# Embedding gather, pairwise field products and a two-layer MLP with sigmoid

A Trainium2 kernel in raw Bass, and a series of changes to it. Each change is traced through the code, then its result is given.

Eight tiles of 128 rows are processed: the GPSIMD queue gathers embedding rows into the two halves of `z`, and the tensor engine transposes them into PSUM. The scalar engine writes the rounded part to `x_hi` and the vector engine the remainder to `x_lo`; the weights are split the same way into `w_hi` and `w_lo`. For each tile `pair_u` and `pair_v` feed the pair products, whose results are copied into `gram`, transposed into `square`, added into `tail` and transposed again as the last rows of the first-layer input. The first layer runs as a list of turns, and `PLAN` places the transposes, pair work and tail work between or within turns, so the tensor, scalar and vector engines walk one `ORDER`. Counting semaphores order the accesses, including dependences between two instructions of the same engine.

## The inputs

The reference program's inputs, by name, type and shape:

~~~text
r_x_dense: float32 [1024, 13]
r_x_sparse: int32 [1024, 26]
L0_rec_emb_tables: float32 [26, 6250, 64]
L0_rec_w1: float32 [2002, 2002]
L0_rec_b1: float32 [2002]
L0_rec_w2: float32 [2002, 1]
L0_rec_b2: float32 [1]
~~~

## The kernel

This version passes the check below.

~~~python
import concourse.bass as bass
from concourse import mybir
from contextlib import ExitStack
def product_interaction_mlp_kernel(nc, x_dense, x_sparse, emb, w1, b1, w2, b2, out):
    fp32 = mybir.dt.float32
    f32r = mybir.dt.float32r
    i32 = mybir.dt.int32
    ALU = mybir.AluOpType
    ACT = mybir.ActivationFunctionType
    AX = mybir.AxisListType
    P = 128
    BATCH, DENSE = x_dense.shape
    FIELDS, VOCAB, K = emb.shape
    HID = w1.shape[0]
    TILES = BATCH // P
    GROUP = 2
    PAIRS = FIELDS * (FIELDS - 1) // 2
    FP = FIELDS // 2
    TAIL = PAIRS + DENSE + 1
    TT = -(-TAIL // P)
    KT = FP + TT
    FIRST_PAIRS = (TT - 1) * P - DENSE - 1
    FULL = (TT - 1) * P
    HEAD = 64
    REST = PAIRS - FIRST_PAIRS - HEAD
    LOW_X = HEAD + REST
    LOW_W = slice(96, 96 + REST)
    SECOND = HEAD + 3 * REST
    PAIR_ROWS = HID - PAIRS
    HALVES = 2
    CW = [502, 500]
    HW = sum(CW)
    HSTEP = HID - HW
    CHUNKS = 4
    COL = [h * HSTEP + o for h in range(HALVES) for o in (0, CW[0])]
    WIDTH = CW * HALVES
    WIDE = 3
    EARLY_PAIRS = 2
    JOINT = [[((0,), 0, 1), ((1,), 0, 1)] + [((0, 1), k, 1) for k in range(1, FP)],
             [((2, 3), k, min(2, FP - k)) for k in range(0, FP, 2)]]
    RUNS = [[(1, [0], [0]), (0, [0], [0]), (1, [0], [1]), (0, [0], [1])]]
    RUNS += [[(1, [k], [0, 1]), (0, [k], [0, 1])] for k in (1, 2, 3)]
    RUNS += [[(0, [k], [0, 1]), (1, [k], [0, 1]), (1, [k + 1], [0, 1]), (0, [k + 1], [0, 1])] for k in (4, 6, 8)]
    RUNS += [[(0, [10], [0, 1]), (1, [10], [0, 1]), (1, [11, 12], [0, 1]), (0, [11, 12], [0, 1])]]
    CLOSE = 2
    BATCHES = [(0, 3), (3, 4), (7, 4), (11, FP - 11)]
    PARTS_OF = [(0, 7), (7, FP - 7)]
    QUAD = 32
    SIDES = 4
    APART = P // SIDES
    GB = 8
    GBANKS = APART // GB
    WARM_UP = 36
    XS = 4
    LEAD = 4
    TAIL_AFTER = {(1, 0, 9): [(0, 1)], (1, 0, 10): [(0, 0)], (2, 0, 4): [(1, 0)]}
    TURN, PIECES_OF, BATCH_OF = [], [], {}
    def add_turn(pair, h, ks, kind, tiles=None, pieces_of=None):
        TURN.append((ks, [3, 2] if h and pair == 0 else [2 * h, 2 * h + 1],
                     [GROUP * pair + b for b in (range(GROUP) if tiles is None else tiles)], kind))
        PIECES_OF.append(len(TURN) - 1 if pieces_of is None else pieces_of)
    for q, turns in enumerate(RUNS):
        for h, ks, tiles in turns:
            BATCH_OF[len(TURN)] = q
            add_turn(0, h, ks, "Z", tiles, len(TURN) - 2 if q == 0 and tiles == [1] else None)
    for pair in range(1, TILES // GROUP):
        for h in range(HALVES):
            split = pair == 1 and h == 0
            last = FP if split else KT
            for ks in [[k] for k in range(last - CLOSE)] + [list(range(last - CLOSE, last))]:
                add_turn(pair, h, ks, "Z" if split else "F")
                for tail_of in TAIL_AFTER.get((pair, h, ks[-1]), []):
                    add_turn(tail_of[0], tail_of[1], list(range(FP, KT)), "E")
    TURNS = len(TURN)
    PIECE = [(u, k) for u in range(TURNS) if PIECES_OF[u] == u for k in TURN[u][0]]
    PIECES = len(PIECE)
    FIRST_PIECE = [PIECE.index((PIECES_OF[u], TURN[u][0][0])) for u in range(TURNS)]
    FREE_AFTER = [max(v for v in range(TURNS) if PIECES_OF[v] == u) + 1 for u, _ in PIECE]
    LOADS = [(m, i) for m in range(PIECES) for i in range(2 if PIECE[m][1] == KT - 1 else 1)]
    FIRST_LOAD = [LOADS.index((m, 0)) for m in range(PIECES)] + [len(LOADS)]
    def sum_in(u, t, c):
        kind = TURN[u][3]
        if kind == "Z" and c == WIDE:
            return ("C", t, BATCH_OF[u])
        return (kind, t, c)
    def sums_of(u):
        _, cs, tiles, kind = TURN[u]
        return [sum_in(u, t, c) for c in cs for t in tiles]
    LAST_OF, FIRST_OF = {}, {}
    for u in range(TURNS):
        for s in sums_of(u):
            LAST_OF[s] = u
            FIRST_OF.setdefault(s, u)
    CLOSED = [s for u in range(TURNS) for s in sums_of(u) if LAST_OF[s] == u]
    SUMS = [s for s in CLOSED if s[0] in "EF"]
    ZSUMS = [s for s in CLOSED if s[0] == "Z" or s[0] == "C" and s[2] == 0]
    ADDED = [s for s in CLOSED if s[0] == "E" or s[0] == "C" and s[2] > 0]
    SIGNALLED = [s for s in CLOSED if s != sums_of(LAST_OF[s])[-1]]
    def kept(t, c):
        return GROUP * c + t % GROUP
    PLAN = {
        ('J', 0): [-0.8, 1.0, 2.1, 5.1, 6.1, 8.9, 10.6, 13.1, 14.6, 17.1, 18.6, 20.1, 20.9, 22.4],
        ('J', 1): [25.3, 25.8, 28.6, 29.9, 33.1, 35.0, 37.4],
        ('O', 0): [15.5, 23.8],
        ('G', 0): [24.7, 24.9, 25.5, 26.2],
        ('R', 0): [28.3],
        ('X', 0): [33.4],
        ('O', 1): [28.1, 29.8],
        ('G', 1): [31.6, 31.7, 31.7, 32.5],
        ('R', 1): [33.4],
        ('X', 1): [35.2],
        ('O', 2): [35.8, 38.3],
        ('G', 2): [40.4, 41.0, 41.2, 42.5],
        ('R', 2): [44.8],
        ('X', 2): [50.7],
        ('O', 3): [44.7, 45.2],
        ('G', 3): [48.2, 48.3, 49.5, 49.6],
        ('R', 3): [50.3],
        ('X', 3): [52.2],
        ('T', 4): [51.2, 51.6, 52.8, 54.2],
        ('O', 4): [53.8, 54.8],
        ('G', 4): [56.1, 56.3, 56.8, 56.9],
        ('R', 4): [58.3],
        ('X', 4): [66.5],
        ('T', 5): [53.5, 54.0, 54.1, 56.0],
        ('O', 5): [60.1, 60.5],
        ('G', 5): [63.9, 64.4, 64.5, 65.5],
        ('R', 5): [65.9],
        ('X', 5): [67.2],
        ('T', 6): [77.4, 77.9, 81.6, 82.0],
        ('O', 6): [86.3, 87.2],
        ('G', 6): [88.7, 88.7, 88.8, 89.1],
        ('R', 6): [90.5],
        ('X', 6): [93.5],
        ('T', 7): [73.6, 73.8, 77.5, 80.1],
        ('O', 7): [91.0, 92.4],
        ('G', 7): [94.7, 95.4, 95.7, 95.7],
        ('R', 7): [96.4],
        ('X', 7): [97.5],
    }
    WARM = []
    KINDS = "JTOGRXW"
    plan = [(int(10 * u + 0.5), KINDS.index(kind), t, q, kind)
            for (kind, t), places in PLAN.items() for q, u in enumerate(places)]
    plan += [(int(10 * u + 0.5), KINDS.index("W"), i, n, "W") for i, (u, n) in enumerate(WARM)]
    EARLY, LATE, WITHIN = {}, {}, {}
    for u, _, t, q, kind in sorted(plan):
        (EARLY if u % 10 < 5 else LATE).setdefault(u // 10, []).append((kind, t, q))
        if u % 10 >= 8:
            WITHIN.setdefault(u // 10 + 1, []).append((kind, t, q))
    FIRST = -1
    ORDER = [e for u in range(FIRST, TURNS) for e in EARLY.get(u, []) + LATE.get(u, [])]
    UNIT = {e: u for u in range(FIRST, TURNS) for e in EARLY.get(u, []) + LATE.get(u, [])}
    def count(kinds, event):
        return sum(e[0] in kinds for e in ORDER[:ORDER.index(event) + 1])
    def between(u):
        return [e for e in EARLY.get(u, []) + LATE.get(u, []) if e not in WITHIN.get(u + 1, [])]
    BANKS = 8
    SEATS = [[] for _ in range(BANKS)]
    SEAT = {}
    def sit(who, b):
        for n in (b, b + 1) if who[0] == "G" else (b,):
            SEATS[n].append(who)
        SEAT[who] = b
    wide_turns = len(BATCH_OF)
    seen = {}
    for u in range(FIRST, TURNS):
        sides = [6, 7] if u < wide_turns else [4, 5, 6, 7]
        here = [s for s in sums_of(u) if FIRST_OF[s] == u] if u >= 0 else []
        for who in here + WITHIN.get(u, []) + between(u):
            kind, t, c = who
            if kind in "OR":
                continue
            if kind == "Z":
                b = GROUP * c + t % GROUP
            elif kind == "F":
                b = GROUP * (c % 2) + t % GROUP
            elif kind == "G":
                b = min(sides[::2], key=lambda n: max(seen.get(n, n - BANKS), seen.get(n + 1, n + 1 - BANKS)))
                seen[b + 1] = len(SEAT) + 1
            else:
                b = min(sides, key=lambda n: seen.get(n, n - BANKS))
            sit(who, b)
            seen[b] = len(SEAT)
    def seated_before(who):
        out = []
        for seats in SEATS:
            n = seats.index(who) if who in seats else 0
            if n and seats[n - 1] not in out:
                out.append(seats[n - 1])
        return out
    def slices_of(event):
        kind, t, q = event
        if kind == "J":
            tiles, first, n = JOINT[t][q]
            return [(b, k) for b in tiles for k in range(first, first + n)]
        first, n = BATCHES[q]
        return [(t, k) for k in range(first, first + n)]
    def slices_event(t, k):
        if t < GROUP * EARLY_PAIRS:
            return next(("J", t // GROUP, q) for q, (tiles, first, n) in enumerate(JOINT[t // GROUP])
                        if t in tiles and first <= k < first + n)
        return next(("T", t, q) for q, (first, n) in enumerate(BATCHES) if first <= k < first + n)
    def placed(q, s):
        quad = (APART * s + GB * q) // QUAD
        m0 = GB * q % QUAD
        return slice(QUAD * quad, QUAD * (quad + 1)), slice(m0, m0 + GB)
    SPL = 6
    RAW = 4
    def turns_before(m):
        return FREE_AFTER[m - SPL] if m >= SPL else 0
    def by_act(t):
        return (0, 1, 2) if t < 4 else (0, 2)
    def act_banks(t, q):
        return sum(len(by_act(b)) for b in range(t)) + sum(g <= q for g in by_act(t))
    def dve_banks(t, q):
        return GBANKS * t + q + 1 - act_banks(t, q)
    ACT_COPIES = (0, 1, 2, 3)
    two = "p a s f b -> p f (a s) b"
    sorted_rows = "p (a s b) -> p s a b"
    emb_rows = emb.rearrange("f v k -> (f v) k")
    def row_of(i):
        return sum(FIELDS - 1 - m for m in range(i))
    with ExitStack() as ctx:
        def sb(name, shape, dt):
            return ctx.enter_context(nc.sbuf_tensor(name, shape, dt))
        def sem(name):
            return ctx.enter_context(nc.semaphore(name))
        idx = sb("idx", [P, TILES, FIELDS], i32)
        ident = sb("ident", [P, P], fp32)
        dense = sb("dense", [P, TILES, DENSE], fp32)
        w2b = sb("w2b", [P, HALVES, HW], fp32)
        b2b = sb("b2b", [TILES, 1], fp32)
        z = sb("z", [P, 2, FIELDS * K], fp32)
        x_hi = sb("x_hi", [P, XS, KT, P], f32r)
        x_lo = sb("x_lo", [P, XS, KT, P], f32r)
        pair_u = sb("pair_u", [P, APART // 2, SIDES, QUAD, 2], f32r)
        pair_v = sb("pair_v", [P, APART // 2, SIDES, QUAD, 2], f32r)
        gram = sb("gram", [P, QUAD, FIELDS], fp32)
        square = sb("square", [P, FIELDS, QUAD], fp32)
        wrap = gram[:].bitcast(i32).rearrange("p (t m) f -> p t (m f)", t=QUAD)[:, 0:TILES, :]
        base = square[:].bitcast(i32).rearrange("p f m -> p (f m)").rearrange("p (t f) -> p t f", f=FIELDS)[:, 0:TILES, :]
        tail = sb("tail", [P, (TT + 1) * P], fp32)
        tail_head = tail[:, FULL:FULL + 3 * HEAD].rearrange("p (c h) -> p c h", c=3)
        tail_rest = tail[:, FULL + 3 * HEAD:FULL + 3 * HEAD + 3 * REST].rearrange("p (c r) -> p c r", c=3)
        w_raw = sb("w_raw", [P, RAW, HW], fp32)
        w_hi = sb("w_hi", [P, SPL, HW], f32r)
        w_lo = sb("w_lo", [P, SPL, HW], f32r)
        zpart = sb("zpart", [P, GROUP * CHUNKS, CW[0]], fp32)
        weighed = sb("weighed", [P, CW[0]], mybir.dt.bfloat16)
        parts = sb("parts", [P, TILES * CHUNKS], fp32)
        logits = sb("logits", [P, TILES], fp32)
        y = sb("y", [TILES, P], fp32)
        early = sb("early", [P, 1], fp32)
        ps = ctx.enter_context(nc.psum_tensor("ps", [P, BANKS, 512], fp32))
        idx_in = sem("idx_in")
        idx_rest = sem("idx_rest")
        dense_in = sem("dense_in")
        w2_in = sem("w2_in")
        b2_in = sem("b2_in")
        w_in = [sem(f"w_in{j}") for j in range(RAW)]
        base_done = sem("base_done")
        ident_zero = sem("ident_zero")
        ident_done = sem("ident_done")
        idx_step = sem("idx_step")
        idx_done = sem("idx_done")
        w2_zero = sem("w2_zero")
        gathered_j = [[sem(f"gathered_j{p}_{q}") for q in range(len(JOINT[p]))] for p in range(EARLY_PAIRS)]
        gathered = [[sem(f"gathered{z}_{q}") for q in range(len(BATCHES))] for z in range(2)]
        transposed = sem("transposed")
        x_hi_done = sem("x_hi_done")
        x_lo_done = sem("x_lo_done")
        pairs_act = sem("pairs_act")
        pairs_dve = sem("pairs_dve")
        gram_made = sem("gram_made")
        gram_act = sem("gram_act")
        gram_dve = sem("gram_dve")
        pad_zero = sem("pad_zero")
        turned = sem("turned")
        tail_done = sem("tail_done")
        w_hi_done = sem("w_hi_done")
        w_lo_done = sem("w_lo_done")
        w_used = sem("w_used")
        sum_made = sem("sum_made")
        zpart_done = sem("zpart_done")
        added = sem("added")
        weighed_done = sem("weighed_done")
        sum_done = sem("sum_done")
        y_made = sem("y_made")
        y_done = sem("y_done")
        out_done = sem("out_done")
        block = ctx.enter_context(nc.Block())
        def ahead(u):
            return [m for m in range(2, PIECES) if max(PIECE[m][0] - LEAD, turns_before(m) - 1, 0) == u]
        def bank(event):
            return ps[:, SEAT[event], :]
        def transfers(n):
            m, i = LOADS[n]
            return {FP: 4, KT - 1: 7 if i else 2}.get(PIECE[m][1], 1)
        def wanted(t, q, s):
            b = SEAT[("G", t, q)]
            of = ps[QUAD * s:QUAD * (s + 1), b:b + 2, :].rearrange("p n (m c) -> p (n m) c", c=P)
            of = of[:, :, QUAD * s:QUAD * (s + 1)].rearrange("p m (r k) -> p m r k", r=2)
            rows, at = placed(q, s)
            return gram[rows, at, :].rearrange("p m (k r) -> p m r k", r=2), of[:, :, :, 0:FP]
        def raw_count(m):
            return 16 * sum(transfers(i) for i in range(m % RAW, m + 1, RAW))
        def raw(n):
            return w_raw[0:SECOND if LOADS[n][1] else P, n % RAW, :]
        def high_of(n):
            m, i = LOADS[n]
            return w_lo[0:SECOND, m % SPL, :] if i else w_hi[:, m % SPL, :]
        def sum_ended(engine, s):
            if s in SIGNALLED:
                engine.wait_ge(sum_made, SIGNALLED.index(s) + 1)
            else:
                engine.wait_ge(w_used, LAST_OF[s] + 1)
        @block.sync
        def _(sp):
            by_tile = x_sparse.rearrange("(t p) f -> p t f", p=P)
            sp.dma_start(idx[:, 0:GROUP, :], by_tile[:, 0:GROUP, :]).then_inc(idx_in, 16)
            def load(n):
                (m, i), slot = LOADS[n], n % RAW
                u, k = PIECE[m]
                lo = min(COL[c] for c in TURN[u][1])
                cols = slice(lo, lo + HW)
                if n >= RAW:
                    sp.wait_ge(w_lo_done, n - RAW + 1)
                def put(at, first, count):
                    sp.dma_start(w_raw[at:at + count, slot, :], w1[first:first + count, cols]).then_inc(w_in[slot], 16)
                if k < FP:
                    put(0, DENSE + P * k, P)
                elif k == FP:
                    put(0, 0, DENSE)
                    sp.dma_start(w_raw[DENSE:DENSE + 1, slot, :], b1[cols].unsqueeze(0)).then_inc(w_in[slot], 16)
                    n = P - DENSE - 1
                    put(DENSE + 1, PAIR_ROWS, n // 16 * 16)
                    put(DENSE + 1 + n // 16 * 16, PAIR_ROWS + n // 16 * 16, n % 16)
                elif k < KT - 1:
                    put(0, PAIR_ROWS + P * (k - FP) - DENSE - 1, P)
                else:
                    put(0, PAIR_ROWS + FIRST_PAIRS, HEAD)
                    if i == 0:
                        put(HEAD, PAIR_ROWS + FIRST_PAIRS, HEAD)
                    else:
                        for c in range(3):
                            at = HEAD + REST * c
                            put(at, HID - REST, 16)
                            put(at + 16, HID - REST + 16, REST - 16)
            load(0)
            sp.dma_start(idx[:, GROUP:TILES, :], by_tile[:, GROUP:TILES, :]).then_inc(idx_rest, 16)
            for n in range(1, 6):
                load(n)
            for n in range(6, len(LOADS)):
                if n == 26:
                    sp.wait_ge(w2_zero, 1)
                    for h in range(HALVES):
                        o = 2 if h else 0
                        sp.dma_start(w2b[:, h, o:HW],
                                     w2[h * HSTEP + o:h * HSTEP + HW, :].rearrange("n o -> o n")
                                     .broadcast_to([P, HW - o])).then_inc(w2_in, 16)
                    sp.dma_start(b2b[:], b2.unsqueeze(0).broadcast_to([TILES, 1])).then_inc(b2_in, 16)
                if n == 14:
                    for b in range(2):
                        for s in range(SIDES):
                            sp.dma_start(dense[APART * s + b:APART * (s + 1):2, :, :],
                                         x_dense.rearrange("(t a s b) d -> s b a t d", a=APART // 2, s=SIDES, b=2)[s, b]
                                         ).then_inc(dense_in, 16)
                load(n)
            sp.wait_ge(y_done, 1)
            sp.dma_start(out.rearrange("(t p) o -> t (p o)", p=P), y[:]).then_inc(out_done, 16)
            sp.wait_ge(out_done, 16)
        @block.gpsimd
        def _(pool):
            nc.gpsimd.iota(base[:], pattern=[[0, TILES], [VOCAB, FIELDS]], base=0,
                           channel_multiplier=0).then_inc(base_done, 1)
            nc.gpsimd.memset(ident[:], 0.0).then_inc(ident_zero, 1)
            pool.wait_ge(ident_zero, 1)
            nc.gpsimd.affine_select(out=ident[:], in_=ident[:], compare_op=ALU.not_equal, fill=1.0, base=0,
                                    pattern=[[-1, P]], channel_multiplier=1).then_inc(ident_done, 1)
            def gather(t, k, done):
                for f in (2 * k, 2 * k + 1):
                    pool.indirect_dma_start(
                        out=z[:, t % 2, K * f:K * (f + 1)], out_offset=None, in_=emb_rows,
                        in_offset=bass.IndirectOffsetOnAxis(ap=idx[:, t, f:f + 1], axis=0),
                    ).then_inc(done, 16)
            pool.wait_ge(idx_done, 1)
            for pair in range(EARLY_PAIRS):
                if pair == 1:
                    pool.wait_ge(idx_done, 2)
                for q, (tiles, first, n) in enumerate(JOINT[pair]):
                    if pair:
                        pool.wait_ge(transposed, count("JTX", slices_event(tiles[-1] - GROUP, first + n - 1)))
                    for k in range(first, first + n):
                        for t in tiles:
                            gather(t, k, gathered_j[pair][q])
            for t in range(GROUP * EARLY_PAIRS, TILES):
                for q, (first, n) in enumerate(BATCHES):
                    pool.wait_ge(transposed, count("JTX", slices_event(t - GROUP, first + n - 1)))
                    for k in range(first, first + n):
                        gather(t, k, gathered[t % 2][q])
        @block.tensor
        def _(pe):
            def bank_free(who):
                for before in seated_before(who):
                    kind, t, q = before
                    if kind == "G" and q in by_act(t):
                        pe.wait_ge(gram_act, act_banks(t, q))
                    elif kind == "G":
                        pe.wait_ge(gram_dve, dve_banks(t, q))
                    elif kind in "JTX":
                        pe.wait_ge(x_lo_done, count("JTX", before))
                    elif kind == "Z" or kind == "C" and q == 0:
                        pe.wait_ge(zpart_done, ZSUMS.index(before) + 1)
                    elif kind in "CE":
                        pe.wait_ge(added, ADDED.index(before) + 1)
                    elif kind == "F":
                        pe.wait_ge(weighed_done, SUMS.index(before) + 1)
            def keep_warm(t, n):
                bank_free(("W", t, n))
                for _ in range(n):
                    nc.tensor.matmul(bank(("W", t, n))[:, 0:P], ident[:], ident[:], start=True, stop=True)
            def transpose_z(event):
                kind, t, q = event
                slices = slices_of(event)
                if kind == "J":
                    pe.wait_ge(gathered_j[t][q], 16 * 2 * len(slices))
                else:
                    pe.wait_ge(gathered[t % 2][q], 16 * 2 * len(slices) * (t // GROUP - EARLY_PAIRS + 1))
                bank_free(event)
                for j, (b, k) in enumerate(slices):
                    last = nc.tensor.transpose(bank(event)[:, P * j:P * (j + 1)],
                                               z[:, b % 2, P * k:P * (k + 1)], ident[:])
                last.then_inc(transposed, 1)
            def pair_products(t, q):
                if q == 0:
                    if t == 0:
                        pe.wait_ge(pad_zero, 1)
                    pe.wait_ge(pairs_act, len(PARTS_OF) * (t + 1))
                    pe.wait_ge(pairs_dve, len(PARTS_OF) * (t + 1))
                bank_free(("G", t, q))
                for g in range(GB):
                    row, b = GB * q + g, SEAT[("G", t, q)] + g // 4
                    last = nc.tensor.matmul(
                        ps[:, b, P * (g % 4):P * (g % 4 + 1)],
                        pair_u[:, row // 2, :, :, row % 2].rearrange("p s f -> p (s f)"),
                        pair_v[:, row // 2, :, :, row % 2].rearrange("p s f -> p (s f)"), start=True, stop=True)
                last.then_inc(gram_made, 1)
            def transpose_tail(t):
                pe.wait_ge(tail_done, t + 1)
                bank_free(("X", t, 0))
                for j in range(TT + 1):
                    last = nc.tensor.transpose(bank(("X", t, 0))[:, P * j:P * (j + 1)].rearrange(sorted_rows, s=SIDES, b=2),
                                               tail[:, P * j:P * (j + 1)], ident[:])
                last.then_inc(transposed, 1)
            def multiply(m):
                ks, cs, tiles, kind = TURN[m]
                lo = min(COL[c] for c in cs)
                def wait_x(done, t, k):
                    if k < FP and k == slices_of(slices_event(t, k))[0][1]:
                        pe.wait_ge(done, count("JTX", slices_event(t, k)))
                    if k == FP:
                        pe.wait_ge(done, count("JTX", ("X", t, 0)))
                def into(c, t):
                    return ps[:, SEAT[sum_in(m, t, c)], 0:WIDTH[c]]
                def of_w(w, c, k):
                    slot, at = (FIRST_PIECE[m] + ks.index(k)) % SPL, COL[c] - lo
                    return w[0:SECOND if k == KT - 1 and w is w_lo else P, slot, at:at + WIDTH[c]]
                def high_parts(c, t, k):
                    s = sum_in(m, t, c)
                    first = FIRST_OF[s] == m and k == ks[0]
                    if first:
                        bank_free(s)
                    wait_x(x_hi_done, t, k)
                    hi = x_hi[:, t % XS, k, :]
                    nc.tensor.matmul(into(c, t), hi, of_w(w_hi, c, k), start=first, stop=False)
                    if k < KT - 1:
                        nc.tensor.matmul(into(c, t), hi, of_w(w_lo, c, k), start=False, stop=False)
                def low_part(c, t, k):
                    s = sum_in(m, t, c)
                    end = LAST_OF[s] == m and k == ks[-1]
                    wait_x(x_lo_done, t, k)
                    if k < KT - 1:
                        low, by = x_lo[:, t % XS, k, :], of_w(w_hi, c, k)
                    else:
                        low, by = x_lo[0:SECOND, t % XS, k, :], of_w(w_lo, c, k)
                    last = nc.tensor.matmul(into(c, t), low, by, start=False, stop=end)
                    if end and s in SIGNALLED:
                        last.then_inc(sum_made, 1)
                    return last
                pe.wait_ge(w_hi_done, FIRST_LOAD[FIRST_PIECE[m] + len(ks)])
                pe.wait_ge(w_lo_done, FIRST_LOAD[FIRST_PIECE[m] + len(ks)])
                if LAST_OF[sums_of(m)[0]] == m or LAST_OF[sums_of(m)[-1]] == m:
                    for c in cs:
                        for t in tiles:
                            for k in ks:
                                high_parts(c, t, k)
                                last = low_part(c, t, k)
                        if c == cs[0]:
                            work_within(m)
                else:
                    for c in cs:
                        for t in tiles:
                            high_parts(c, t, ks[0])
                    work_within(m)
                    for c in cs:
                        for t in tiles:
                            last = low_part(c, t, ks[0])
                last.then_inc(w_used, 1)
            PARTS = {"J": lambda t, q: transpose_z(("J", t, q)), "T": lambda t, q: transpose_z(("T", t, q)),
                     "G": pair_products, "R": lambda t, q: None,
                     "X": lambda t, _: transpose_tail(t), "O": lambda t, q: None, "W": keep_warm}
            def work_within(u):
                for kind, t, q in WITHIN.get(u, []):
                    PARTS[kind](t, q)
            pe.wait_ge(ident_done, 1)
            for _ in range(WARM_UP):
                nc.tensor.matmul(ps[:, BANKS - 1, 0:P], ident[:], ident[:], start=True, stop=True)
            for u in range(FIRST, TURNS):
                if u >= 0:
                    multiply(u)
                for kind, t, q in between(u):
                    PARTS[kind](t, q)
            pe.wait_ge(sum_done, 1)
            nc.tensor.transpose(ps[0:TILES, BANKS - 1, 0:P], logits[:], ident[:]).then_inc(y_made, 1)
        @block.scalar
        def _(act):
            def split_piece(m):
                if turns_before(m):
                    act.wait_ge(w_used, turns_before(m))
                for n in range(FIRST_LOAD[m], FIRST_LOAD[m + 1]):
                    act.wait_ge(w_in[n % RAW], raw_count(n))
                    nc.scalar.copy(high_of(n), raw(n)).then_inc(w_hi_done, 1)
            def high_z(event):
                kind, t, _ = event
                slices = slices_of(event)
                act.wait_ge(transposed, count("JTX", event))
                (t, k), n = slices[0], slices[-1][1] - slices[0][1] + 1
                b = len(slices) // n
                nc.scalar.copy(x_hi[:, t % XS:t % XS + b, k:k + n, :],
                               bank(event)[:, 0:b * n * P].rearrange("p (t k b) -> p t k b", t=b, b=P)
                               ).then_inc(x_hi_done, 1)
            def pair_operands(t, q):
                first, n = PARTS_OF[q]
                if q == 0 and t >= 1:
                    act.wait_ge(gram_made, GBANKS * t)
                act.wait_ge(x_hi_done, count("JTX", slices_event(t, first + n - 1)))
                for par in range(2):
                    high = x_hi[K * par:K * (par + 1), t % XS, first:first + n, :].rearrange(
                        "p f (g b) -> p f g b", b=2)
                    at = QUAD // 2 * par + first
                    nc.scalar.copy(pair_u[0:K, :, :, at:at + n, :].rearrange(two), high)
                    if t in ACT_COPIES:
                        nc.scalar.copy(pair_v[K:2 * K, :, :, at:at + n, :].rearrange(two), high)
                    last = nc.scalar.mul(pair_v[0:K, :, :, at:at + n, :].rearrange(two),
                                         high.bitcast(fp32), 0.5)
                last.then_inc(pairs_act, 1)
            def read_pairs(t, q):
                if q in by_act(t):
                    if q == by_act(t)[0] and t >= 1:
                        act.wait_ge(turned, t)
                    act.wait_ge(gram_made, GBANKS * t + q + 1)
                    for s in range(SIDES):
                        to, of = wanted(t, q, s)
                        last = nc.scalar.copy(to, of)
                    last.then_inc(gram_act, 1)
            def high_tail(t):
                act.wait_ge(transposed, count("JTX", ("X", t, 0)))
                nc.scalar.copy(x_hi[:, t % XS, FP:KT, :].rearrange("p k b -> p (k b)"),
                               bank(("X", t, 0))[:, 0:TT * P])
                nc.scalar.copy(x_lo[:, t % XS, KT - 1, :], bank(("X", t, 0))[:, TT * P:(TT + 1) * P]
                               ).then_inc(x_hi_done, 1)
            def keep_z_part(s):
                kind, t, c = s
                c = WIDE if kind == "C" else c
                sum_ended(act, s)
                if kind == "Z" and t >= GROUP:
                    act.wait_ge(weighed_done, SUMS.index(("E", t - GROUP, c)) + 1)
                nc.scalar.copy(zpart[:, kept(t, c), 0:WIDTH[c]], ps[:, SEAT[s], 0:WIDTH[c]]
                               ).then_inc(zpart_done, 1)
            PARTS = {"J": lambda t, q: high_z(("J", t, q)), "T": lambda t, q: high_z(("T", t, q)),
                     "O": pair_operands, "G": read_pairs, "R": lambda t, q: None,
                     "W": lambda t, q: None,
                     "X": lambda t, _: high_tail(t)}
            act.wait_ge(ident_done, 1)
            nc.scalar.activation(early[:], ident[:, 0:1], ACT.Sigmoid)
            for m in range(2):
                split_piece(m)
            for u in range(FIRST, TURNS):
                for s in ZSUMS:
                    if LAST_OF[s] == u:
                        keep_z_part(s)
                for kind, t, q in EARLY.get(u, []):
                    PARTS[kind](t, q)
                for m in ahead(u):
                    split_piece(m)
                for kind, t, q in LATE.get(u, []):
                    PARTS[kind](t, q)
            act.wait_ge(b2_in, 16)
            act.wait_ge(y_made, 1)
            nc.scalar.activation(y[:], ps[0:TILES, BANKS - 1, 0:P], ACT.Sigmoid, bias=b2b[:]).then_inc(y_done, 1)
        @block.vector
        def _(dve):
            def make_rows(tiles, loaded, step):
                dve.wait_ge(loaded, 16)
                i, w = idx[:, tiles, :], wrap[:, tiles, :]
                nc.vector.tensor_scalar(w, i, 0, VOCAB, ALU.is_lt, ALU.mult).then_inc(idx_step, 1)
                dve.wait_ge(idx_step, step + 1)
                nc.vector.tensor_tensor(i, i, w, ALU.add).then_inc(idx_step, 1)
                dve.wait_ge(idx_step, step + 2)
                nc.vector.tensor_scalar(i, i, VOCAB - 1, 0, ALU.min, ALU.max).then_inc(idx_step, 1)
                dve.wait_ge(idx_step, step + 3)
                dve.wait_ge(base_done, 1)
                nc.vector.tensor_tensor(i, i, base[:, tiles, :], ALU.add).then_inc(idx_done, 1)
            make_rows(slice(0, GROUP), idx_in, 0)
            nc.vector.memset(tail[:, FULL + P + SECOND:], 0.0)
            nc.vector.memset(tail[:, DENSE:DENSE + 1], 1.0)
            nc.vector.memset(w2b[:, 1, 0:2], 0.0).then_inc(w2_zero, 1)
            def split_piece(m):
                for n in range(FIRST_LOAD[m], FIRST_LOAD[m + 1]):
                    dve.wait_ge(w_hi_done, n + 1)
                    high, low = high_of(n), w_lo[:, m % SPL, :]
                    if PIECE[m][1] == KT - 1:
                        at = LOW_W if LOADS[n][1] else slice(HEAD, P)
                        high, low = high[at, :], high[at, :]
                    else:
                        at = slice(0, P)
                    nc.vector.tensor_tensor(low, raw(n)[at, :], high, ALU.subtract).then_inc(w_lo_done, 1)
            def low_z(event):
                kind, t, _ = event
                slices = slices_of(event)
                dve.wait_ge(x_hi_done, count("JTX", event))
                (t, k), n = slices[0], slices[-1][1] - slices[0][1] + 1
                b = len(slices) // n
                nc.vector.tensor_tensor(x_lo[:, t % XS:t % XS + b, k:k + n, :],
                                        bank(event)[:, 0:b * n * P].rearrange("p (t k b) -> p t k b", t=b, b=P),
                                        x_hi[:, t % XS:t % XS + b, k:k + n, :],
                                        ALU.subtract).then_inc(x_lo_done, 1)
            def pair_operands(t, q):
                first, n = PARTS_OF[q]
                if q == 0 and t >= 1:
                    dve.wait_ge(gram_made, GBANKS * t)
                dve.wait_ge(x_lo_done, count("JTX", slices_event(t, first + n - 1)))
                for par in range(2):
                    at = QUAD // 2 * par + first
                    for pairs, x in ((pair_u, x_lo), (pair_v, x_hi))[0:1 if t in ACT_COPIES else 2]:
                        last = nc.vector.tensor_copy(
                            pairs[K:2 * K, :, :, at:at + n, :].rearrange("p a s f b -> p (a s) f b"),
                            x[K * par:K * (par + 1), t % XS, first:first + n, :].rearrange(
                                "p f (g b) -> p g f b", b=2))
                last.then_inc(pairs_dve, 1)
            def read_pairs(t, q):
                if q not in by_act(t):
                    if t >= 1:
                        dve.wait_ge(turned, t)
                    dve.wait_ge(gram_made, GBANKS * t + q + 1)
                    for s in range(SIDES):
                        to, of = wanted(t, q, s)
                        last = nc.vector.tensor_copy(to, of)
                    last.then_inc(gram_dve, 1)
            def make_tail(t):
                if t == 0:
                    dve.wait_ge(dense_in, 16 * 2 * SIDES)
                dve.wait_ge(gram_act, act_banks(t, GBANKS - 1))
                dve.wait_ge(gram_dve, dve_banks(t, GBANKS - 1))
                nc.vector.transpose(square[:].rearrange("p j (k r) -> p j r k", r=2),
                                    gram[:].rearrange("p (r m) j -> p j r m", r=2)).then_inc(turned, 1)
                if t >= 1:
                    dve.wait_ge(transposed, count("JTX", ("X", t - 1, 0)))
                nc.vector.tensor_copy(tail[:, 0:DENSE], dense[:, t, :])
                dve.wait_ge(turned, t + 1)
                for i in range(FIELDS - 1):
                    for lo, hi in ((0, FIRST_PAIRS), (FIRST_PAIRS, PAIRS - REST), (PAIRS - REST, PAIRS)):
                        first, end = max(lo, row_of(i)), min(hi, row_of(i + 1))
                        if first >= end:
                            continue
                        j, n = i + 1 + first - row_of(i), end - first
                        right, below = square[:, i, j:j + n], square[:, j:j + n, i]
                        if lo == 0:
                            to = tail[:, DENSE + 1 + first:DENSE + 1 + end]
                        else:
                            right = right.unsqueeze(1).broadcast_to([P, 3, n])
                            below = below.unsqueeze(1).broadcast_to([P, 3, n])
                            to = (tail_rest if hi == PAIRS else tail_head)[:, :, first - lo:end - lo]
                        last = nc.vector.tensor_tensor(to, right, below, ALU.add)
                last.then_inc(tail_done, 1)
            def low_tail(t):
                dve.wait_ge(x_hi_done, count("JTX", ("X", t, 0)))
                nc.vector.tensor_tensor(x_lo[:, t % XS, FP:KT - 1, :].rearrange("p k b -> p (k b)"),
                                        bank(("X", t, 0))[:, 0:FULL],
                                        x_hi[:, t % XS, FP:KT - 1, :].rearrange("p k b -> p (k b)"),
                                        ALU.subtract)
                last = x_lo[0:LOW_X, t % XS, KT - 1, :]
                nc.vector.tensor_tensor(last, bank(("X", t, 0))[0:LOW_X, TT * P:(TT + 1) * P], last,
                                        ALU.subtract).then_inc(x_lo_done, 1)
            def add_kept(s):
                kind, t, c = s
                c = WIDE if kind == "C" else c
                whole = zpart[:, kept(t, c), 0:WIDTH[c]]
                if kind == "C" and s[2] > 1 or kind == "E" and c == WIDE:
                    before = ("C", t, (s[2] if kind == "C" else len(RUNS)) - 1)
                    dve.wait_ge(added, ADDED.index(before) + 1)
                else:
                    dve.wait_ge(zpart_done, ZSUMS.index(("C", t, 0) if kind == "C" else ("Z", t, c)) + 1)
                sum_ended(dve, s)
                nc.vector.tensor_tensor(whole, ps[:, SEAT[s], 0:WIDTH[c]], whole, ALU.add).then_inc(added, 1)
                return whole
            def second_layer(s):
                kind, t, c = s
                n = SUMS.index(s)
                if n == 0:
                    dve.wait_ge(w2_in, 32)
                if kind == "E":
                    acc = add_kept(s)
                    dve.wait_ge(added, ADDED.index(s) + 1)
                else:
                    acc = ps[:, SEAT[s], 0:WIDTH[c]]
                    sum_ended(dve, s)
                if n:
                    dve.wait_ge(weighed_done, n)
                at = CW[0] * (c % 2)
                nc.vector.scalar_tensor_tensor(
                    out=weighed[:, 0:WIDTH[c]], in0=acc, scalar=0.0,
                    in1=w2b[:, c // 2, at:at + WIDTH[c]], op0=ALU.max, op1=ALU.mult,
                    accum_out=parts[:, CHUNKS * t + c:CHUNKS * t + c + 1]).then_inc(weighed_done, 1)
            PARTS = {"J": lambda t, q: low_z(("J", t, q)), "T": lambda t, q: low_z(("T", t, q)),
                     "O": pair_operands, "G": read_pairs, "R": lambda t, _: make_tail(t),
                     "W": lambda t, q: None,
                     "X": lambda t, _: low_tail(t)}
            split_piece(0)
            for pairs in (pair_u, pair_v):
                pads = pairs[:].bitcast(fp32).rearrange("p a s (r k) b -> p (a s) r (k b)", r=2)
                last = nc.vector.memset(pads[:, :, :, 2 * FP:], 0.0)
            last.then_inc(pad_zero, 1)
            split_piece(1)
            make_rows(slice(GROUP, TILES), idx_rest, 3)
            for u in range(FIRST, TURNS):
                for s in CLOSED:
                    if LAST_OF[s] == u and s in SUMS:
                        second_layer(s)
                    elif LAST_OF[s] == u and s in ADDED:
                        add_kept(s)
                for kind, t, q in EARLY.get(u, []):
                    PARTS[kind](t, q)
                for m in ahead(u):
                    split_piece(m)
                for kind, t, q in LATE.get(u, []):
                    PARTS[kind](t, q)
            dve.wait_ge(weighed_done, len(SUMS))
            nc.vector.tensor_reduce(out=logits[:], in_=parts[:].rearrange("p (t c) -> p t c", c=CHUNKS),
                                    axis=AX.X, op=ALU.add).then_inc(sum_done, 1)
_INS = ['r_x_dense', 'r_x_sparse', 'L0_rec_emb_tables', 'L0_rec_w1', 'L0_rec_b1', 'L0_rec_w2', 'L0_rec_b2']
_OUTS = [((1024, 1), 'float32')]
def kernel(**inputs):
    import numpy as _np
    import concourse.bacc as _bacc
    from concourse import mybir as _mybir
    from concourse.bass_utils import run_bass_kernel_spmd as _run
    nc = _bacc.Bacc("TRN2", target_bir_lowering=False, num_devices=1)
    arrays, args = {}, []
    for name in _INS:
        a = _np.ascontiguousarray(inputs[name])
        arrays[f"in_{name}_dram"] = a
        args.append(nc.dram_tensor(f"in_{name}_dram", a.shape, _mybir.dt.from_np(a.dtype), kind="ExternalInput").ap())
    for i, (shape, dtype) in enumerate(_OUTS):
        dt = _mybir.dt.from_np(_np.dtype(dtype))
        args.append(nc.dram_tensor(f"out_{i}_dram", shape, dt, kind="ExternalOutput").ap())
    product_interaction_mlp_kernel(nc, *args)
    r = _run(nc, [arrays], core_ids=[0])
    return r.results[0]["out_0_dram"]
~~~

## The check

Each version is built for the chip and then run in the instruction-level simulator with its race detector on. The run must end, and the outputs must be finite and agree with the reference within bounds. A version can fail by a data race (a PSUM bank conflict among them), a semaphore race, a deadlock, NaN or inf, wrong values, a read of memory that it has not written, or a refusal by the build. The simulator fills memory that was never written with NaN and refuses most reads of bytes that still belong to an earlier tile.

## Change 1, to the kernel above

~~~diff
--- before.py
+++ after.py
@@ -210,12 +210,11 @@
     def turns_before(m):
         return FREE_AFTER[m - SPL] if m >= SPL else 0
     def by_act(t):
-        return (0, 1, 2) if t < 4 else (0, 2)
+        return (0, 1, 2, 3)
     def act_banks(t, q):
         return sum(len(by_act(b)) for b in range(t)) + sum(g <= q for g in by_act(t))
     def dve_banks(t, q):
         return GBANKS * t + q + 1 - act_banks(t, q)
-    ACT_COPIES = (0, 1, 2, 3)
     two = "p a s f b -> p f (a s) b"
     sorted_rows = "p (a s b) -> p s a b"
     emb_rows = emb.rearrange("f v k -> (f v) k")
@@ -549,11 +548,7 @@
                     high = x_hi[K * par:K * (par + 1), t % XS, first:first + n, :].rearrange(
                         "p f (g b) -> p f g b", b=2)
                     at = QUAD // 2 * par + first
-                    nc.scalar.copy(pair_u[0:K, :, :, at:at + n, :].rearrange(two), high)
-                    if t in ACT_COPIES:
-                        nc.scalar.copy(pair_v[K:2 * K, :, :, at:at + n, :].rearrange(two), high)
-                    last = nc.scalar.mul(pair_v[0:K, :, :, at:at + n, :].rearrange(two),
-                                         high.bitcast(fp32), 0.5)
+                    last = nc.scalar.copy(pair_u[0:K, :, :, at:at + n, :].rearrange(two), high)
                 last.then_inc(pairs_act, 1)
             def read_pairs(t, q):
                 if q in by_act(t):
@@ -643,7 +638,11 @@
                 dve.wait_ge(x_lo_done, count("JTX", slices_event(t, first + n - 1)))
                 for par in range(2):
                     at = QUAD // 2 * par + first
-                    for pairs, x in ((pair_u, x_lo), (pair_v, x_hi))[0:1 if t in ACT_COPIES else 2]:
+                    nc.vector.tensor_scalar(
+                        pair_v[0:K, :, :, at:at + n, :].rearrange("p a s f b -> p (a s) f b"),
+                        x_hi[K * par:K * (par + 1), t % XS, first:first + n, :].rearrange(
+                            "p f (g b) -> p g f b", b=2).bitcast(fp32), 0.5, None, ALU.mult)
+                    for pairs, x in ((pair_u, x_lo), (pair_v, x_hi)):
                         last = nc.vector.tensor_copy(
                             pairs[K:2 * K, :, :, at:at + n, :].rearrange("p a s f b -> p (a s) f b"),
                             x[K * par:K * (par + 1), t % XS, first:first + n, :].rearrange(
@@ -662,7 +661,8 @@
                 if t == 0:
                     dve.wait_ge(dense_in, 16 * 2 * SIDES)
                 dve.wait_ge(gram_act, act_banks(t, GBANKS - 1))
-                dve.wait_ge(gram_dve, dve_banks(t, GBANKS - 1))
+                if t >= 1:
+                    dve.wait_ge(tail_done, t)
                 nc.vector.transpose(square[:].rearrange("p j (k r) -> p j r k", r=2),
                                     gram[:].rearrange("p (r m) j -> p j r m", r=2)).then_inc(turned, 1)
                 if t >= 1:
~~~

The change gives all four banks of each `gram` to the scalar engine, moves the `pair_v` fills to the vector engine, and has `make_tail` wait on `tail_done` instead of `gram_dve`. Two things are to be checked: whether `make_tail` transposes only a complete `gram` into a `square` no longer being read, and whether the vector engine's `pair_v` writes follow their `x_hi` producers and precede `pair_products`.

With `by_act` returning `(0, 1, 2, 3)`, `act_banks(t, GBANKS - 1)` is 4t + 4. The scalar `read_pairs` issues four copies per bank and the last increments `gram_act`. The Trainium skill's PSUM page gives the scalar and vector queues as strict FIFO, so the `gram_act` wait covers all 16 copies of the tile; the vector engine now writes none. The scalar engine refills `gram` only once `turned` reaches t. The t-th `tail_done` increment sits on the last add of tile t - 1, so from t = 1 `dve.wait_ge(tail_done, t)` puts the transpose after every read of `square`. At t = 0 the earlier reads are those of `make_rows` through `base`, which precede the `pairs_dve` increments that lead to `gram_act`. The first place holds.

The vector `pair_operands` waits for an `x_lo_done` count produced by `low_z`, which itself waited for the same count of `x_hi_done`; the `x_hi` slices are therefore written. For `q == 0` it also waits for `gram_made` at 4t, so the previous tile's products have read `pair_v`.

`tensor_scalar` fills rows `0:K` and the loop's second copy rows `K:2 * K`. That copy ends the part and increments `pairs_dve`; `pair_products` waits for 2(t + 1), two parts per tile.

Verdict: it passes the check.

Result: the version passed the check.

## Change 2, to the kernel above

~~~diff
--- before.py
+++ after.py
@@ -53,6 +53,8 @@
     WARM_UP = 36
     XS = 4
     LEAD = 4
+    AHEAD = 2.5
+    SPREAD = 0.6
     TAIL_AFTER = {(1, 0, 9): [(0, 1)], (1, 0, 10): [(0, 0)], (2, 0, 4): [(1, 0)]}
     TURN, PIECES_OF, BATCH_OF = [], [], {}
     def add_turn(pair, h, ks, kind, tiles=None, pieces_of=None):
@@ -201,6 +203,13 @@
             return next(("J", t // GROUP, q) for q, (tiles, first, n) in enumerate(JOINT[t // GROUP])
                         if t in tiles and first <= k < first + n)
         return next(("T", t, q) for q, (first, n) in enumerate(BATCHES) if first <= k < first + n)
+    GATHERS = [(b, f) for pair in range(EARLY_PAIRS) for tiles, first, n in JOINT[pair]
+               for k in range(first, first + n) for b in tiles for f in (2 * k, 2 * k + 1)]
+    GATHERS += [(t, f) for t in range(GROUP * EARLY_PAIRS, TILES) for f in range(FIELDS)]
+    GATE, due = {}, TURNS
+    for t, f in reversed(GATHERS):
+        due = min(due - SPREAD, UNIT[slices_event(t, f // 2)] - AHEAD)
+        GATE[(t, f)] = int(due)
     def placed(q, s):
         quad = (APART * s + GB * q) // QUAD
         m0 = GB * q % QUAD
@@ -252,6 +261,7 @@
         logits = sb("logits", [P, TILES], fp32)
         y = sb("y", [TILES, P], fp32)
         early = sb("early", [P, 1], fp32)
+        pause = sb("pause", [P, 1], fp32)
         ps = ctx.enter_context(nc.psum_tensor("ps", [P, BANKS, 512], fp32))
         idx_in = sem("idx_in")
         idx_rest = sem("idx_rest")
@@ -289,6 +299,7 @@
         y_made = sem("y_made")
         y_done = sem("y_done")
         out_done = sem("out_done")
+        paused = sem("paused")
         block = ctx.enter_context(nc.Block())
         def ahead(u):
             return [m for m in range(2, PIECES) if max(PIECE[m][0] - LEAD, turns_before(m) - 1, 0) == u]
@@ -380,10 +391,14 @@
                                     pattern=[[-1, P]], channel_multiplier=1).then_inc(ident_done, 1)
             def gather(t, k, done):
                 for f in (2 * k, 2 * k + 1):
+                    if GATE[(t, f)] > 0:
+                        pool.wait_ge(w_used, GATE[(t, f)])
                     pool.indirect_dma_start(
                         out=z[:, t % 2, K * f:K * (f + 1)], out_offset=None, in_=emb_rows,
                         in_offset=bass.IndirectOffsetOnAxis(ap=idx[:, t, f:f + 1], axis=0),
                     ).then_inc(done, 16)
+                    nc.gpsimd.memset(pause[:], 0.0).then_inc(paused, 1)
+                    pool.wait_ge(paused, GATHERS.index((t, f)) + 1)
             pool.wait_ge(idx_done, 1)
             for pair in range(EARLY_PAIRS):
                 if pair == 1:
~~~

The change holds each gather whose `GATE`, computed from the plan, is positive until `w_used` reaches it, and follows every gather with a `pause` memset and a wait on `paused`. Two things are to be checked: whether every `GATE` value is reached by `w_used` without needing the gather it holds back, and whether the order of `GATHERS` matches the order of the `gather` calls, so that each `paused` count is right.

Walking `reversed(GATHERS)`, `due` drops by at least 0.6 per step and stays at or below `UNIT[...] - AHEAD`. A positive `GATE` is therefore at least 2.5 below the unit of its own event and of every event gathered later. `w_used` reaches g once turns 0 to g - 1 have ended. The last gather, (7, 25), belongs to the transpose placed at 80.1: `due` is 77.5 and the gate 77, so it needs turns 0 to 76, while the tensor engine asks for that slice in unit 80. Tile 7's transposes start at 73.6, before tile 6's at 77.4, and the `min` lowers tile 6's gates accordingly. The turns a gate counts need only earlier gathers, so each gate opens.

`GATHERS` nests pair, `JOINT` entry, k, tile and field, as the calls to `gather` do. For tiles 4 to 7, `BATCHES` covers k = 0 to 12 in order, which is `range(FIELDS)`.

All 208 entries are distinct. Each gather issues one memset that adds 1 to `paused`, so index + 1 is exactly the number issued, and the wait also separates successive writes of `pause`.

Verdict: it passes the check.

Result: the version passed the check.

## Change 3, on top of change 2

~~~diff
--- before.py
+++ after.py
@@ -261,7 +261,6 @@
         logits = sb("logits", [P, TILES], fp32)
         y = sb("y", [TILES, P], fp32)
         early = sb("early", [P, 1], fp32)
-        pause = sb("pause", [P, 1], fp32)
         ps = ctx.enter_context(nc.psum_tensor("ps", [P, BANKS, 512], fp32))
         idx_in = sem("idx_in")
         idx_rest = sem("idx_rest")
@@ -299,7 +298,6 @@
         y_made = sem("y_made")
         y_done = sem("y_done")
         out_done = sem("out_done")
-        paused = sem("paused")
         block = ctx.enter_context(nc.Block())
         def ahead(u):
             return [m for m in range(2, PIECES) if max(PIECE[m][0] - LEAD, turns_before(m) - 1, 0) == u]
@@ -389,16 +387,26 @@
             pool.wait_ge(ident_zero, 1)
             nc.gpsimd.affine_select(out=ident[:], in_=ident[:], compare_op=ALU.not_equal, fill=1.0, base=0,
                                     pattern=[[-1, P]], channel_multiplier=1).then_inc(ident_done, 1)
+            def landed(n):
+                t, f = GATHERS[n]
+                event = slices_event(t, f // 2)
+                if t < GROUP * EARLY_PAIRS:
+                    done, earlier = gathered_j[event[1]][event[2]], 0
+                else:
+                    done, earlier = gathered[t % 2][event[2]], 2 * BATCHES[event[2]][1] * (t // GROUP - EARLY_PAIRS)
+                mine = sum(1 for b, g in GATHERS[:n + 1] if slices_event(b, g // 2) == event)
+                pool.wait_ge(done, 16 * (earlier + mine))
             def gather(t, k, done):
                 for f in (2 * k, 2 * k + 1):
+                    n = GATHERS.index((t, f))
                     if GATE[(t, f)] > 0:
                         pool.wait_ge(w_used, GATE[(t, f)])
+                    if n and n % 4 == 0:
+                        landed(n - 1)
                     pool.indirect_dma_start(
                         out=z[:, t % 2, K * f:K * (f + 1)], out_offset=None, in_=emb_rows,
                         in_offset=bass.IndirectOffsetOnAxis(ap=idx[:, t, f:f + 1], axis=0),
                     ).then_inc(done, 16)
-                    nc.gpsimd.memset(pause[:], 0.0).then_inc(paused, 1)
-                    pool.wait_ge(paused, GATHERS.index((t, f)) + 1)
             pool.wait_ge(idx_done, 1)
             for pair in range(EARLY_PAIRS):
                 if pair == 1:
@@ -677,7 +685,8 @@
                 if t == 0:
                     dve.wait_ge(dense_in, 16 * 2 * SIDES)
                 dve.wait_ge(gram_act, act_banks(t, GBANKS - 1))
-                dve.wait_ge(gram_dve, dve_banks(t, GBANKS - 1))
+                if t >= 1:
+                    dve.wait_ge(tail_done, t)
                 nc.vector.transpose(square[:].rearrange("p j (k r) -> p j r k", r=2),
                                     gram[:].rearrange("p (r m) j -> p j r m", r=2)).then_inc(turned, 1)
                 if t >= 1:
~~~

The change replaces the `pause` memsets with a `landed` wait before every fourth gather, and has `make_tail` wait on `tail_done` instead of `gram_dve`. Two things are to be checked: whether each count in `landed` equals the increments issued so far on that `gathered_j` or `gathered` semaphore, and whether every vector-engine copy into `gram` is complete before the transpose into `square` reads it.

`landed(n - 1)` counts the entries of one event up to the gather just issued, plus those of the earlier tile sharing its semaphore. For n = 4, the entry (1, 1) is the second on its own `gathered_j` semaphore, and the wait is 32. For n = 204, the entry (7, 21) gives `mine` 8 and `earlier` 8, so 256; tiles 5 and 7 have issued 16 gathers there. These counts match.

`by_act(0)` is `(0, 1, 2)`, so the vector engine copies bank 3 of tile 0 in its own `read_pairs` at 26.2 and increments `gram_dve`. `make_tail(0)` follows at 28.3. Its `gram_act` wait is for 3, all scalar copies, and `if t >= 1:` skips `tail_done`. Between them, `pair_operands(1, 0)` waits for `gram_made` at 4 and an `x_lo_done` count from 13.1, both fulfilled without the bank 3 copies.

The transpose thus reads vector writes that no semaphore has ordered before it: a race on `gram`. Other vector copies run in between, and the Trainium skill's VectorE page says one intervening op removes the stale read it measured, so the broken rule is the check's.

Verdict: it fails with a data race.

Result: the version failed with a data race.

~~~text
RaceCondition: Single-core race (core 0)
READ(gram) without proper synchronization with prior op WRITE(gram) which is DVE instruction #78, but this READ is only synchronized with DVE instructions through #75.
Prior Instruction I-5037 : DVE TensorCopy wait:S[gram_made]>=4 out=[dt.float32@gram_set+624:[[832, 32], [26, 8], [1, 2], [2, 13]]] in=[dt.float32@ps_set+3072:[[4096, 32], [128, 8], [16, 2], [1, 13]]] 
Current Instruction I-5051 : DVE StreamTranspose wait:S[gram_act]>=3 out=[dt.float32@square_set:[[832, 128], [32, 26], [1, 2], [2, 16]]] in=[dt.float32@gram_set:[[832, 128], [1, 26], [26, 32]]]  update:S[turned]++1
~~~

## Change 4, on top of change 2

~~~diff
--- before.py
+++ after.py
@@ -261,7 +261,6 @@
         logits = sb("logits", [P, TILES], fp32)
         y = sb("y", [TILES, P], fp32)
         early = sb("early", [P, 1], fp32)
-        pause = sb("pause", [P, 1], fp32)
         ps = ctx.enter_context(nc.psum_tensor("ps", [P, BANKS, 512], fp32))
         idx_in = sem("idx_in")
         idx_rest = sem("idx_rest")
@@ -299,7 +298,6 @@
         y_made = sem("y_made")
         y_done = sem("y_done")
         out_done = sem("out_done")
-        paused = sem("paused")
         block = ctx.enter_context(nc.Block())
         def ahead(u):
             return [m for m in range(2, PIECES) if max(PIECE[m][0] - LEAD, turns_before(m) - 1, 0) == u]
@@ -391,14 +389,10 @@
                                     pattern=[[-1, P]], channel_multiplier=1).then_inc(ident_done, 1)
             def gather(t, k, done):
                 for f in (2 * k, 2 * k + 1):
-                    if GATE[(t, f)] > 0:
-                        pool.wait_ge(w_used, GATE[(t, f)])
                     pool.indirect_dma_start(
                         out=z[:, t % 2, K * f:K * (f + 1)], out_offset=None, in_=emb_rows,
                         in_offset=bass.IndirectOffsetOnAxis(ap=idx[:, t, f:f + 1], axis=0),
                     ).then_inc(done, 16)
-                    nc.gpsimd.memset(pause[:], 0.0).then_inc(paused, 1)
-                    pool.wait_ge(paused, GATHERS.index((t, f)) + 1)
             pool.wait_ge(idx_done, 1)
             for pair in range(EARLY_PAIRS):
                 if pair == 1:
~~~

The change removes the `GATE` waits on `w_used`, the `pause` memsets and the `paused` semaphore, which leaves the `idx_done` and `transposed` waits to hold the gathers back. Two things are to be checked: whether the `transposed` waits alone keep each gather from overwriting slices of `z` still to be read, and whether the `gathered_j` and `gathered` counts still tell the tensor engine that its slices have landed.

Tile t uses half `t % 2` of `z`, so what a gather overwrites belongs to tile t - 2. Before each group from tile 2 on the GPSIMD queue waits for `transposed` up to that tile's event at slice `first + n - 1`. For tile 4's batch `(3, 4)` the last slice is k = 6, in the joint event placed at 29.9; the events holding k = 2 to 5 stand at 25.8 and 28.6, ahead of it. The tensor engine increments `transposed` once per J, T or X event in `ORDER`, on the event's last transpose, and its matmuls complete in program order. Every overwritten slice has been read.

Each joint event has its own `gathered_j` semaphore. The first of pair 1 has two tiles, two slices and two fields: 8 gathers, 128 increments, against a wait of 16 * 2 * 4 = 128.

On `gathered[0][1]` tile 4 issues 8 gathers and waits for 128; tile 6 issues 8 more and waits for 256. Tile 6's group starts only after `transposed` counts tile 4's event, which follows the wait for 128, so its increments cannot stand in for tile 4's.

Verdict: it passes the check.

Result: the version passed the check.

## Change 5, on top of change 4

~~~diff
--- before.py
+++ after.py
@@ -387,8 +387,22 @@
             pool.wait_ge(ident_zero, 1)
             nc.gpsimd.affine_select(out=ident[:], in_=ident[:], compare_op=ALU.not_equal, fill=1.0, base=0,
                                     pattern=[[-1, P]], channel_multiplier=1).then_inc(ident_done, 1)
+            def landed(n):
+                t, f = GATHERS[n]
+                event = slices_event(t, f // 2)
+                if t < GROUP * EARLY_PAIRS:
+                    done, earlier = gathered_j[event[1]][event[2]], 0
+                else:
+                    done, earlier = gathered[t % 2][event[2]], 2 * BATCHES[event[2]][1] * (t // GROUP - EARLY_PAIRS)
+                mine = sum(1 for b, g in GATHERS[:n + 1] if slices_event(b, g // 2) == event)
+                pool.wait_ge(done, 16 * (earlier + mine))
             def gather(t, k, done):
                 for f in (2 * k, 2 * k + 1):
+                    n = GATHERS.index((t, f))
+                    if GATE[(t, f)] > 0:
+                        pool.wait_ge(w_used, GATE[(t, f)])
+                    if n and n % 4 == 0:
+                        landed(n - 1)
                     pool.indirect_dma_start(
                         out=z[:, t % 2, K * f:K * (f + 1)], out_offset=None, in_=emb_rows,
                         in_offset=bass.IndirectOffsetOnAxis(ap=idx[:, t, f:f + 1], axis=0),
@@ -558,11 +572,7 @@
                     high = x_hi[K * par:K * (par + 1), t % XS, first:first + n, :].rearrange(
                         "p f (g b) -> p f g b", b=2)
                     at = QUAD // 2 * par + first
-                    nc.scalar.copy(pair_u[0:K, :, :, at:at + n, :].rearrange(two), high)
-                    if t in ACT_COPIES:
-                        nc.scalar.copy(pair_v[K:2 * K, :, :, at:at + n, :].rearrange(two), high)
-                    last = nc.scalar.mul(pair_v[0:K, :, :, at:at + n, :].rearrange(two),
-                                         high.bitcast(fp32), 0.5)
+                    last = nc.scalar.copy(pair_u[0:K, :, :, at:at + n, :].rearrange(two), high)
                 last.then_inc(pairs_act, 1)
             def read_pairs(t, q):
                 if q in by_act(t):
~~~

The change adds `GATE` waits and a `landed` wait before every fourth gather, and removes the scalar engine's two writes into `pair_v` from its `pair_operands`. Two things are to be checked: whether each count in `landed` equals the increments issued so far on its semaphore, and whether every part of `pair_v` that `pair_products` reads is still written for each tile.

`landed(n - 1)` waits on the semaphore of the gather just issued. For n = 140 the entry is (5, 9), fourth of its batch on `gathered[1][1]`: `earlier` is 0, `mine` 4, the wait 64. For n = 192 the entry is (7, 9): `earlier` is 8, `mine` 4, the wait 192, and 12 gathers have been issued there. The counts equal the increments issued, and a gather already issued completes by itself.

`pair_v` has 32 field slots per group. The pad memset, through `pads[:, :, :, 2 * FP:]`, fills slots 13 to 15 and 29 to 31. The scalar `pair_operands` now writes only `pair_u`. The vector one slices its list with `[0:1 if t in ACT_COPIES else 2]`; `ACT_COPIES` is `(0, 1, 2, 3)`, so for tile 0 it too writes only `pair_u`.

`pairs_act` and `pairs_dve` still reach 2, so `pair_products(0, 0)` proceeds. Its matmul reads `pair_v[:, row // 2, :, :, row % 2]`, all 32 slots on 128 partitions, of which 26 slots have never been written. The first pair product reads unwritten memory.

Verdict: it reads memory that it has not written, or goes out of bounds.

Result: the version read memory that it had not written, or went out of bounds.

~~~text
RuntimeError: Attempt to read data for sbuf tensor pair_v (id: 15) accessed memory that's partially uninitialized
~~~

## Change 6, on top of change 1

~~~diff
--- before.py
+++ after.py
@@ -99,44 +99,44 @@
     def kept(t, c):
         return GROUP * c + t % GROUP
     PLAN = {
-        ('J', 0): [-0.8, 1.0, 2.1, 5.1, 6.1, 8.9, 10.6, 13.1, 14.6, 17.1, 18.6, 20.1, 20.9, 22.4],
-        ('J', 1): [25.3, 25.8, 28.6, 29.9, 33.1, 35.0, 37.4],
-        ('O', 0): [15.5, 23.8],
-        ('G', 0): [24.7, 24.9, 25.5, 26.2],
-        ('R', 0): [28.3],
-        ('X', 0): [33.4],
-        ('O', 1): [28.1, 29.8],
-        ('G', 1): [31.6, 31.7, 31.7, 32.5],
+        ('J', 0): [-1.0, 1.0, 2.1, 5.1, 6.1, 8.9, 10.6, 13.1, 14.6, 17.1, 18.7, 20.1, 20.7, 22.2],
+        ('J', 1): [25.4, 25.8, 28.6, 29.9, 33.1, 35.0, 36.0],
+        ('O', 0): [16.7, 24.3],
+        ('G', 0): [24.9, 25.6, 25.8, 26.5],
+        ('R', 0): [29.3],
+        ('X', 0): [30.4],
+        ('O', 1): [26.9, 27.7],
+        ('G', 1): [30.4, 31.6, 31.7, 32.5],
         ('R', 1): [33.4],
-        ('X', 1): [35.2],
-        ('O', 2): [35.8, 38.3],
-        ('G', 2): [40.4, 41.0, 41.2, 42.5],
-        ('R', 2): [44.8],
-        ('X', 2): [50.7],
-        ('O', 3): [44.7, 45.2],
-        ('G', 3): [48.2, 48.3, 49.5, 49.6],
-        ('R', 3): [50.3],
+        ('X', 1): [35.0],
+        ('O', 2): [37.4, 38.8],
+        ('G', 2): [41.1, 41.3, 41.9, 42.7],
+        ('R', 2): [47.2],
+        ('X', 2): [50.3],
+        ('O', 3): [42.0, 45.9],
+        ('G', 3): [48.3, 48.9, 49.5, 49.6],
+        ('R', 3): [49.7],
         ('X', 3): [52.2],
-        ('T', 4): [51.2, 51.6, 52.8, 54.2],
-        ('O', 4): [53.8, 54.8],
-        ('G', 4): [56.1, 56.3, 56.8, 56.9],
-        ('R', 4): [58.3],
-        ('X', 4): [66.5],
-        ('T', 5): [53.5, 54.0, 54.1, 56.0],
-        ('O', 5): [60.1, 60.5],
-        ('G', 5): [63.9, 64.4, 64.5, 65.5],
-        ('R', 5): [65.9],
-        ('X', 5): [67.2],
-        ('T', 6): [77.4, 77.9, 81.6, 82.0],
-        ('O', 6): [86.3, 87.2],
-        ('G', 6): [88.7, 88.7, 88.8, 89.1],
-        ('R', 6): [90.5],
+        ('T', 4): [51.4, 52.2, 52.3, 54.7],
+        ('O', 4): [52.3, 54.8],
+        ('G', 4): [56.4, 57.0, 57.7, 59.7],
+        ('R', 4): [62.0],
+        ('X', 4): [64.8],
+        ('T', 5): [51.7, 54.7, 55.1, 55.6],
+        ('O', 5): [60.8, 61.4],
+        ('G', 5): [64.3, 64.6, 64.7, 65.7],
+        ('R', 5): [65.7],
+        ('X', 5): [67.4],
+        ('T', 6): [76.8, 78.2, 82.8, 84.6],
+        ('O', 6): [85.1, 85.4],
+        ('G', 6): [88.4, 88.4, 88.6, 88.7],
+        ('R', 6): [88.9],
         ('X', 6): [93.5],
-        ('T', 7): [73.6, 73.8, 77.5, 80.1],
-        ('O', 7): [91.0, 92.4],
-        ('G', 7): [94.7, 95.4, 95.7, 95.7],
-        ('R', 7): [96.4],
-        ('X', 7): [97.5],
+        ('T', 7): [70.6, 76.4, 76.5, 80.6],
+        ('O', 7): [90.6, 90.9],
+        ('G', 7): [94.3, 95.0, 95.5, 95.6],
+        ('R', 7): [96.0],
+        ('X', 7): [97.2],
     }
     WARM = []
     KINDS = "JTOGRXW"
@@ -661,8 +661,7 @@
                 if t == 0:
                     dve.wait_ge(dense_in, 16 * 2 * SIDES)
                 dve.wait_ge(gram_act, act_banks(t, GBANKS - 1))
-                if t >= 1:
-                    dve.wait_ge(tail_done, t)
+                dve.wait_ge(gram_dve, dve_banks(t, GBANKS - 1))
                 nc.vector.transpose(square[:].rearrange("p j (k r) -> p j r k", r=2),
                                     gram[:].rearrange("p (r m) j -> p j r m", r=2)).then_inc(turned, 1)
                 if t >= 1:
~~~

The change moves many `PLAN` entries and has `make_tail` wait on `gram_dve` instead of `tail_done`. Two things are to be checked: whether every engine walking the new `PLAN` reaches each producer without a circular wait, and whether each transpose into `square` is ordered by some wait after the previous tile's adds that read `square`.

`pair_operands(3, 0)`, at 42.0, waits for `gram_made` at 12, which the tensor engine supplies at bank 3 of tile 2, at 42.7. Those products take the PSUM banks of bank 1, whose scalar copy stands at 41.3, before 42.0. `make_tail(3)`, at 49.7, waits for the tail transpose placed at 50.3, which needs `tail_done` at 3 from `make_tail(2)`, at 47.2. Neither wait closes a circle.

All `gram` copies are scalar, so `dve_banks(3, 3)` is 16 - 16 = 0 and the `gram_dve` wait is empty. The `gram_act` wait leads back through `gram_made` to `pairs_dve` at 8, incremented by `pair_operands(3, 1)` at 45.9, before tile 2's adds at 47.2. The scalar wait on `turned` at 3 reaches only tile 2's transpose. The tail transpose that waits for those adds comes after 49.7.

Tile 3's transpose therefore writes `square` unordered against tile 2's adds reading it: a race. On the chip these are one strict FIFO queue with `split_piece` subtractions in between, so the broken rule is the check's.

Verdict: it fails with a data race.

Result: the version failed with a data race.

~~~text
RaceCondition: Single-core race (core 0)
WRITE(square) without proper synchronization with prior op READ(square) which is DVE instruction #235, but this WRITE is only synchronized with DVE instructions through #233.
Prior Instruction I-5116 : DVE TensorTensor wait:S[turned]>=3 out=[dt.float32@tail_set+14:[[512, 128], [1, 25]]] in=[dt.float32@square_set+1:[[832, 128], [1, 25]], dt.float32@square_set+32:[[832, 128], [32, 25]]] op=AluOpType.add 
Current Instruction I-5151 : DVE StreamTranspose wait:S[gram_dve]>=0 out=[dt.float32@square_set:[[832, 128], [32, 26], [1, 2], [2, 16]]] in=[dt.float32@gram_set:[[832, 128], [1, 26], [26, 32]]]  update:S[turned]++1
~~~
